# A change to a kernel

A Trainium2 kernel in Tile for eight cores. Each change is traced through the code before it is run; then its result is given, and at the end why.

## The inputs

From the reference program:

~~~python
kernel_name = 'mk_conv_preact_d2_conv_nchw64_d5a6e7'
~~~

The reference program's inputs, by name, type and shape, before any split over the cores:

~~~text
x: bfloat16 [8, 64, 256, 256]
L0_conv_w_LL: bfloat16 [64, 64]
L0_conv_b_LL: bfloat16 [64]
L0_conv_w_LH: bfloat16 [64, 64]
L0_conv_b_LH: bfloat16 [64]
L0_conv_w_HL: bfloat16 [64, 64]
L0_conv_b_HL: bfloat16 [64]
L0_conv_w_HH: bfloat16 [64, 64]
L0_conv_b_HH: bfloat16 [64]
L1_conv_weights1: bfloat16 [64, 64, 32, 32]
L1_conv_weights2: bfloat16 [64, 64, 32, 32]
~~~

## The kernel

This version passes the check below.

~~~python
import math
import ml_dtypes
import numpy as np
from concourse import bass, mybir
from concourse.libnrt import ArmIdentity
from concourse.kernels.custom_comms.operand import get_peer_info
_CORES = ("core_a", "core_b", "hbm")
_RANK_ARM = {a.logical: a for a in (ArmIdentity(k, n=128) for k in range(128))}
BF = mybir.dt.bfloat16
F32 = mybir.dt.float32
ALU = mybir.AluOpType
ACT = mybir.ActivationFunctionType
NB = 8
XR = 6
def input_shard_spec():
    return {
        "x": (None, None, _CORES, None),
        "L1_conv_weights1": (None, None, None, _CORES),
        "L1_conv_weights2": (None, None, None, _CORES),
    }
def _tables():
    n = np.arange(256)
    end = (n == 0) | (n == 255)
    eps_n = np.where(end, 1.0, 2.0)
    low = np.arange(32)
    kk = np.concatenate([low, 224 + low])
    eps_k = np.where((kk == 0) | (kk == 255), 1.0, 2.0)
    cos_l = np.cos(np.pi * n[:, None] * low[None, :] / 255.0)
    cos_k = np.cos(np.pi * n[:, None] * kk[None, :] / 255.0)
    dwf = eps_n[:, None] * cos_l
    dw = np.stack([dwf, dwf[n ^ 1]], 1).reshape(2, 128, 64).transpose(1, 0, 2)
    b01 = np.stack([dwf[0::2].sum(0), dwf[1::2].sum(0)])
    b3 = np.concatenate([-b01.sum(0, keepdims=True), b01]).reshape(3, 8, 4).transpose(0, 2, 1)
    b3 = np.repeat(b3[:, :, :, None], 16, 3).reshape(3, 512).astype(np.float32)
    dh = (eps_n[:, None] * cos_k).reshape(128, 2, 64)
    ck = (cos_k * eps_k[None, :]).T.reshape(2, 2, 16, 128, 2).transpose(1, 0, 2, 4, 3)
    cl = (cos_l * np.where(low == 0, 1.0, 2.0)[None, :]).T
    bf = ml_dtypes.bfloat16
    sgn = np.array([1.0, -1.0])
    mix = np.zeros((2, 64, 2, 2, 2, 64), np.float32)
    bc = np.zeros((4, 2, 3), np.float32)
    for s2 in range(2):
        for a in range(2):
            for eh in range(2):
                for ew in range(2):
                    mix[s2, :, a, eh, ew, :] = 0.25 * sgn[s2 * eh] * sgn[a * ew] * np.eye(64)
                    bc[2 * a + s2, eh, 1 + ew] = 0.5 * sgn[s2 * eh] * sgn[a * ew]
    w1 = np.zeros((128, 774), np.float32)
    w1[:, 0:512] = mix.reshape(128, 512)
    w1[:, 512:640] = np.eye(128)
    w1[:4, 640:646] = bc.reshape(4, 6)
    w2 = np.zeros((128, 640), np.float32)
    w1[:, 646:774] = dw.reshape(128, 128)
    w2[:, 0:128] = dh.reshape(128, 128)
    w2[:64, 128:384] = ck.reshape(64, 256)
    w2[:32, 384:640] = cl
    f = np.zeros((128, 132), np.float32)
    p = np.arange(128)
    f[:, 0:128] = ((p[:, None] % 64) // 2 == (p[None, :] % 64) // 2)
    for q in range(128):
        if q % 32 < 16:
            f[q, 128 + q % 2] = 1.0 / 32.0
            f[q, 130 + q % 2] = 1.0 / (32.0 * 4096.0)
    dc = np.zeros((8, 128, 1), np.float32)
    dc[0, :64, 0] = 510.0 * 510.0
    return w1.astype(bf), w2.astype(bf), f, dc, b3
def kernel(tc, ins, outs):
    nc = tc.nc
    out = outs[0]
    x = ins["x"]
    pid = nc.partition_id()
    t_w1, t_w2, t_f, t_dc, t_b3 = _tables()
    d_w1 = nc.inline_tensor(t_w1, name="tab_w1")
    d_w2 = nc.inline_tensor(t_w2, name="tab_w2")
    d_f = nc.inline_tensor(t_f, name="tab_f")
    d_b3 = nc.inline_tensor(t_b3, name="tab_b3")
    d_dc = nc.inline_tensor(t_dc, name="tab_dc")
    with (
        tc.tile_pool(name="cst", bufs=1) as cst,
        tc.tile_pool(name="wk", bufs=2) as wk,
        tc.tile_pool(name="one", bufs=1) as one,
        tc.tile_pool(name="pb", bufs=2, space=bass.MemoryType.PSUM) as pb,
        tc.tile_pool(name="ps", bufs=2, space=bass.MemoryType.PSUM) as ps,
    ):
        w1t = cst.tile([128, 774], BF, name="w1t")
        w2t = cst.tile([128, 640], BF, name="w2t")
        fc = cst.tile([128, 132], F32, name="fc")
        dcm = cst.tile([128, 1], F32, name="dcm")
        wl1 = cst.tile([128, 64, 128], BF, name="wl1")
        wm = cst.tile([128, 2, 128], F32, name="wm")
        wsum = cst.tile([128, 128], F32, name="wsum")
        bconst = cst.tile([128, 2], F32, name="bconst")
        wn = cst.tile([128, 2, 64], BF, name="wn")
        eps_t = cst.tile([128, 1], F32, name="eps_t")
        b4 = cst.tile([4, 64], BF, name="b4")
        csrc = cst.tile([1, 64], BF, name="csrc")
        cdst = cst.tile([8, NB, 64], BF, name="cdst")
        xb = [cst.tile([128, 16, 256], BF, name=f"xb{i}") for i in range(XR)]
        slots_d = cst.tile([128, 3, 4096], BF, name="slots_d")
        slots_x = [cst.tile([128, 4, 4096], BF, name=f"slots_x{i}") for i in range(2)]
        sg = [cst.tile([128, 2, 128], F32, name=f"sg{i}") for i in range(2)]
        yr = [cst.tile([128, 4, 2, 64], BF, name=f"yr{i}") for i in range(4)]
        b3 = cst.tile([3, 512], F32, name="b3")
        bc3 = cst.tile([3, 128], F32, name="bc3")
        mr3 = [cst.tile([128, 3], F32, name=f"mr3{i}") for i in range(2)]
        gall = [cst.tile([128, 16, 2, 64], BF, name=f"gall{i}") for i in range(3)]
        tz = [cst.tile([128, 64, 2, 2], BF, name=f"tz{i}") for i in range(2)]
        acc = [cst.tile([128, 2, 8], F32, name=f"acc{i}") for i in range(2)]
        mix = w1t[:, 0:512].rearrange("p (a e f) -> p a e f", a=2, e=2)
        idb = w1t[:, 512:640]
        bcf = w1t[0:4, 640:646].rearrange("p (h d) -> p h d", h=2)
        dw = w1t[:, 646:774].rearrange("p (c l) -> p c l", c=2)
        dh = w2t[:, 0:128].rearrange("p (d k) -> p d k", d=2)
        ck = w2t[0:64, 128:384].rearrange("p (d u) -> p d u", d=2)
        cl = w2t[:, 384:640]
        gm = fc[:, 0:128]
        wmode = wl1
        def load_x(b, n=1):
            t = xb[b % XR]
            s = 16 // n
            for j in range(n):
                for d in range(2):
                    nc.sync.dma_start(
                        out=t[64 * d : 64 * d + 64, s * j : s * j + s],
                        in_=x[b].rearrange("c (u d) w -> d c u w", d=2)[d][:, s * j : s * j + s],
                    )
        nc.gpsimd.memset(eps_t[:], 1e-5)
        warm = cst.tile([128, 1], F32, name="warm")
        nc.scalar.activation(out=warm[:], in_=eps_t[:], func=ACT.Sqrt)
        load_x(0, 2)
        for s, nm in enumerate("LL LH HL HH".split()):
            nc.gpsimd.dma_start(out=wn[64 * (s % 2) : 64 * (s % 2) + 64, s // 2], in_=ins["L0_conv_w_" + nm][:, :])
            nc.gpsimd.dma_start(out=b4[s : s + 1, :], in_=ins["L0_conv_b_" + nm][:].rearrange("(p o) -> p o", p=1))
        nc.gpsimd.dma_start(out=dcm[:], in_=d_dc[bass.ds(pid, 1), :, :].rearrange("r p o -> p (r o)"))
        nc.sync.dma_start(out=fc[:], in_=d_f[:, :])
        nc.sync.dma_start(out=w1t[:], in_=d_w1[:, :])
        nc.sync.dma_start(out=b3[:], in_=d_b3[:, :])
        load_x(1, 2)
        nc.sync.dma_start(out=w2t[:], in_=d_w2[:, :])
        def behind(ap):
            nc.sync.keepalive_nop([nc.sync.lower_ap(ap)])
        raw = [xb[XR - 2], xb[XR - 1]]
        prev = w2t[:]
        for o in range(2):
            for h, nm in enumerate(("L1_conv_weights1", "L1_conv_weights2")):
                behind(prev)
                prev = raw[o][64 * h : 64 * h + 64]
                nc.sync.dma_start(out=prev, in_=ins[nm][:, 32 * o : 32 * o + 32].rearrange("i o k l -> i o (k l)"))
        for b in range(2, XR - 2):
            for d in range(2):
                behind(prev)
                prev = xb[b][64 * d : 64 * d + 64]
                nc.sync.dma_start(out=prev, in_=x[b].rearrange("c (u d) w -> d c u w", d=2)[d])
        for i in range(2):
            nc.gpsimd.memset(tz[i][:], 0.0)
            nc.gpsimd.memset(acc[i][:], 0.0)
            nc.gpsimd.memset(mr3[i][:], 0.0)
        nc.gpsimd.memset(csrc[:], 0.0)
        for i in range(3):
            nc.vector.memset(gall[i][:], 0.0)
        recv = [t[:] for t in (slots_d, *slots_x, *sg, *yr, *gall, cdst)]
        with (
            tc.collective(replica_groups=[list(range(8))], shared_outs=recv, sems=10 * NB) as cc,
            tc.manual_schedule(engines={mybir.EngineType.PE, mybir.EngineType.DVE, mybir.EngineType.Activation, mybir.EngineType.Pool, mybir.EngineType.SP}),
        ):
            e1, e2, ey, e3, ec, ls, pd0, pd1, px0, px1 = (cc.sems[i * NB : (i + 1) * NB] for i in range(10))
            flight = []
            def stats_send(st, b, which, sem):
                pst = ps.tile([128, 512], F32, name="sm")
                nc.tensor.matmul(pst[0:2, 0:128], lhsT=st[:], rhs=gm, start=True, stop=True)
                so = wk.tile([2, 128], F32, name=f"so{which}")
                nc.vector.tensor_copy(out=so[:], in_=pst[0:2, 0:128])
                q = 32 * (b % 4)
                dst = sg[which][q : q + 16, b // 4, :]
                n = cc.remote_dma_broadcast_einops(dst, so[:], remote_sem=sem, repeat="R p f -> S (R p) f")
                cc.wait_inc(sem, n, acquire=[dst])
            def stats_recv(b, which):
                q = 32 * (b % 4)
                pst = ps.tile([128, 512], F32, name="sm")
                sel = fc[q : q + 16, 128 + 2 * which : 130 + 2 * which]
                nc.tensor.matmul(pst[:, 0:2], lhsT=sg[which][q : q + 16, b // 4, :], rhs=sel, start=True, stop=True)
                ms = wk.tile([128, 2], F32, name=f"ms{which}")
                nc.vector.tensor_copy(out=ms[:], in_=pst[:, 0:2])
                r = wk.tile([128, 1], F32, name=f"r{which}")
                nc.vector.scalar_tensor_tensor(out=r[:], in0=ms[:, 0:1], scalar=ms[:, 0:1], in1=ms[:, 1:2], op0=ALU.mult, op1=ALU.subtract)
                nc.vector.tensor_scalar(out=r[:], in0=r[:], scalar1=0.0, scalar2=None, op0=ALU.min)
                nc.scalar.activation(out=r[:], in_=r[:], func=ACT.Sqrt, bias=eps_t[:], scale=-1.0)
                nc.vector.reciprocal(out=r[:], in_=r[:])
                return ms, r
            def spectrum(b):
                t = xb[b % XR]
                sp = spec[b] = wk.tile([128, 2, 4, 8, 16], BF, name="spec", bufs=3)
                for uh in range(2):
                    xts = []
                    for wc in range(2):
                        xt = one.tile([128, 8, 128], BF, name="xt", bufs=4)
                        xts.append(xt)
                        pt = pb.tile([128, 8, 128], BF, name="pt")
                        for u in range(8):
                            nc.tensor.transpose(pt[:, u], t[:, 8 * uh + u, 128 * wc : 128 * wc + 128], idb)
                        if wc and b:
                            nc.vector.tensor_copy(out=xt[:], in_=pt[:])
                        else:
                            nc.scalar.copy(out=xt[:], in_=pt[:])
                        yield
                    pd_ = ps.tile([128, 512], F32, name="sm")
                    pv = pd_[:].rearrange("p (u f) -> p u f", u=8)
                    for u in range(8):
                        for wc in range(2):
                            nc.tensor.matmul(pv[:, u], lhsT=xts[wc][:, u, :], rhs=dw[:, wc], start=wc == 0, stop=wc == 1)
                    for i in range(2):
                        nc.scalar.copy(
                            out=sp[:, i, :, :, 8 * uh : 8 * uh + 8],
                            in_=pd_[:].rearrange("p (u t s j) -> p t j s u", u=8, t=2, s=8)[:, i])
                    yield
            def s1(b):
                t = xb[b % XR]
                st6 = wk.tile([128, 8, 6], F32, name="st6")
                for i in range(8):
                    nc.vector.bn_stats(out=st6[:, i, :], in_=t[:, 2 * i : 2 * i + 2, :].rearrange("p u w -> p (u w)"))
                    yield
                st = wk.tile([128, 2], F32, name="st1")
                nc.vector.bn_aggr(out=st[:], in_=st6[:].rearrange("p a b -> p (a b)"))
                nc.vector.scalar_tensor_tensor(out=st[:, 1:2], in0=st[:, 0:1], scalar=st[:, 0:1], in1=st[:, 1:2], op0=ALU.mult, op1=ALU.add)
                stats_send(st, b, 0, e1[b])
                yield
            def prep_weights():
                pst = ps.tile([128, 512], F32, name="sm")
                pw = pst[:, 0:256].rearrange("p (e h o) -> p e h o", e=2, h=2)
                for dy in range(2):
                    for eh in range(2):
                        for a in range(2):
                            nc.tensor.matmul(pw[64 * dy : 64 * dy + 64, :, eh ^ dy, :], lhsT=wn[:, a, :], rhs=mix[:, a, eh, :], start=a == 0, stop=a == 1)
                for h in range(2):
                    nc.tensor.matmul(pst[64 * h : 64 * h + 64, 256:258], lhsT=b4[:], rhs=bcf[:, h, 1:3], start=True, stop=True)
                    nc.tensor.matmul(pst[0:3, 384 + 64 * h : 448 + 64 * h], lhsT=bcf[:, h, :], rhs=b4[:], start=True, stop=True)
                nc.scalar.copy(out=wm[:].rearrange("p a b -> p (a b)"), in_=pst[:, 0:256])
                nc.scalar.copy(out=bconst[:], in_=pst[:, 256:258])
                nc.scalar.copy(out=bc3[:], in_=pst[0:3, 384:512])
                nc.gpsimd.tensor_tensor(out=wsum[:], in0=wm[:, 0], in1=wm[:, 1], op=ALU.add)
            def s2(b):
                t = xb[b % XR]
                ms, r = stats_recv(b, 0)
                yield
                a = wk.tile([128, 2, 128], BF, name="a")
                nc.vector.tensor_scalar(out=a[:], in0=wm[:], scalar1=r[:], scalar2=None, op0=ALU.mult)
                mr = mr3[b % 2]
                nc.vector.tensor_tensor(out=mr[:, 0:1], in0=ms[:, 0:1], in1=r[:], op=ALU.mult)
                pst = ps.tile([128, 512], F32, name="sm")
                nc.tensor.matmul(pst[:, 0:1], lhsT=wsum[:], rhs=mr[:, 0:1], start=True, stop=True)
                nc.tensor.matmul(pst[0:3, 128:256], lhsT=mr[:], rhs=wsum[:], start=True, stop=True)
                mwr = wk.tile([128, 1], F32, name="mwr")
                nc.vector.tensor_copy(out=mwr[:], in_=pst[:, 0:1])
                bias = wk.tile([128, 2], F32, name="bias")
                nc.vector.tensor_scalar(out=bias[:], in0=bconst[:], scalar1=mwr[:], scalar2=None, op0=ALU.subtract)
                row = wk.tile([3, 128], F32, name="row")
                nc.vector.tensor_tensor(out=row[:], in0=pst[0:3, 128:256], in1=bc3[:], op=ALU.add)
                ac = acc[b % 2]
                def group(g):
                    xv = t[:, 4 * g : 4 * g + 4, :].rearrange("p u (v d) -> p d u v", d=2)
                    bigs = [pb.tile([128, 512], F32, name="big", bufs=4) for _ in range(2)]
                    for dx in range(2):
                        for k in range(2):
                            nc.tensor.matmul(bigs[dx][:], lhsT=a[:, dx ^ k, :], rhs=xv[:, k], start=k == 0, stop=(k == 1 and dx == 0))
                        if dx:
                            nc.tensor.matmul(bigs[dx][:], lhsT=idb, rhs=xv[:, dx], start=False, stop=True)
                    for dx in range(2):
                        src = bigs[dx][:].rearrange("p (u v) -> p u v", u=4)
                        ao = ac[:, 0, 2 * g + dx : 2 * g + dx + 1]
                        if dx:
                            nc.scalar.activation(out=xv[:, dx], in_=src, func=ACT.Identity, bias=bias[:, dx : dx + 1], scale=1.0, accum_out=ao)
                        else:
                            nc.vector.scalar_tensor_tensor(out=xv[:, dx], in0=src, scalar=bias[:, dx : dx + 1], in1=xv[:, dx], op0=ALU.add, op1=ALU.add, accum_out=ao)
                def square(g):
                    junk = one.tile([128, 1024], BF, name="junk")
                    v = t[:, 4 * g : 4 * g + 4, :].rearrange("p u w -> p (u w)")
                    if b == 0 and g % 2:
                        nc.vector.scalar_tensor_tensor(out=junk[:], in0=v, scalar=1.0, in1=v, op0=ALU.mult, op1=ALU.mult, accum_out=ac[:, 1, g : g + 1])
                    else:
                        nc.scalar.activation(out=junk[:], in_=v, func=ACT.Square, accum_out=ac[:, 1, g : g + 1])
                yield
                group(0)
                yield
                group(1)
                square(0)
                yield
                sp = spec[b]
                py = ps.tile([128, 512], F32, name="sm")
                for j in range(4):
                    o = py[:, 128 * j : 128 * j + 128]
                    z0, z1 = (sp[:, i, j].rearrange("p s u -> p (s u)") for i in range(2))
                    nc.tensor.matmul(o, lhsT=z0, rhs=a[:, 0, :], start=True, stop=False)
                    nc.tensor.matmul(o, lhsT=z1, rhs=a[:, 1, :], start=False, stop=False)
                    nc.tensor.matmul(o, lhsT=z0, rhs=idb, start=False, stop=False)
                    nc.tensor.matmul(o, lhsT=b3[:, 128 * j : 128 * j + 128], rhs=row[:], start=False, stop=True)
                ys = wk.tile([128, 512], BF, name="ys")
                nc.vector.tensor_copy(out=ys[:], in_=py[:])
                n = cc.remote_dma_broadcast_einops(
                    yr[b % 4][:].rearrange("p j d o -> p (j d o)"), ys[:], remote_sem=ey[b],
                    rearrange="R (S u) f -> S (R u) f", sizes={"S": 8, "u": 16})
                cc.wait_inc(ey[b], n, acquire=[yr[b % 4][:]])
                square(1)
                yield
                group(2)
                yield
                group(3)
                square(2)
                yield
                square(3)
                st = wk.tile([128, 2], F32, name="st2")
                nc.vector.tensor_reduce(out=st[:], in_=ac[:], op=ALU.add, axis=mybir.AxisListType.X)
                stats_send(st, b, 1, e2[b])
                yield
            def s3(b):
                y = yr[b % 4]
                ms, r = stats_recv(b, 1)
                yield
                pst = ps.tile([128, 512], F32, name="sm")
                for l in range(4):
                    for h in range(2):
                        for d in range(2):
                            nc.tensor.matmul(
                                pst[64 * h : 64 * h + 64, 32 * l : 32 * l + 32],
                                lhsT=y[:, l, d, :], rhs=dh[:, d, 32 * h : 32 * h + 32],
                                start=d == 0, stop=d == 1)
                md = wk.tile([128, 1], F32, name="md")
                nc.vector.tensor_tensor(out=md[:], in0=ms[:, 0:1], in1=dcm[:], op=ALU.mult)
                z = tz[b % 2]
                zv = z[:].rearrange("p (k l) m h -> p k l m h", l=4)
                for h in range(2):
                    q = slice(64 * h, 64 * h + 64)
                    src = pst[q, 0:128].rearrange("p (l m k) -> p k l m", l=4, m=2)
                    nc.vector.tensor_scalar(out=zv[q, :, :, :, h], in0=src, scalar1=r[q], scalar2=None, op0=ALU.mult)
                nc.vector.tensor_scalar(out=z[0:64, 0, 0, 0:1], in0=pst[0:64, 0:1], scalar1=md[0:64], scalar2=r[0:64], op0=ALU.subtract, op1=ALU.mult)
                yield
                pf = ps.tile([128, 512], F32, name="sm")
                for m in range(64):
                    nc.tensor.matmul(pf[:, 4 * m : 4 * m + 4], lhsT=wmode[:, m, :], rhs=z[:, m].rearrange("p m h -> p (m h)"), start=True, stop=True)
                f = wk.tile([128, 4, 4, 16], BF, name="f")
                nc.vector.tensor_copy(out=f[:], in_=pf[:, 0:256].rearrange("p (k l j) -> p l j k", k=16, l=4))
                yield
                ptt = pb.tile([128, 8, 128], BF, name="pt")
                for l in range(4):
                    nc.tensor.transpose(ptt[0:64, l, :], f[:, l].rearrange("p j k -> p (j k)"), idb)
                ft = wk.tile([64, 4, 64], BF, name="ft")
                tv = ptt[:, 0:4, :].rearrange("p l (o m) -> p m l o", m=2)
                nc.vector.tensor_copy(out=ft[0:32], in_=tv[0:32, 0])
                nc.scalar.copy(out=ft[32:64], in_=tv[32:64, 1])
                yield
                pg = ps.tile([128, 512], F32, name="sm")
                gs = wk.tile([128, 2, 4, 64], BF, name="gs")
                for d in range(2):
                    nc.tensor.matmul(pg[:, 256 * d : 256 * d + 256], lhsT=ck[:, d, :], rhs=ft[:].rearrange("p l o -> p (l o)"), start=True, stop=True)
                nc.scalar.copy(out=gs[:, 0].rearrange("p l o -> p (l o)"), in_=pg[:, 0:256])
                nc.vector.tensor_copy(out=gs[:, 1].rearrange("p l o -> p (l o)"), in_=pg[:, 256:512])
                ga = gall[b % 3]
                if b:
                    nc.gpsimd.keepalive_nop([nc.gpsimd.lower_ap(gall[(b - 1) % 3][0:32])])
                if b >= 2:
                    nc.gpsimd.clobber_nop([nc.gpsimd.lower_ap(gall[(b + 1) % 3][0:32])])
                n = 0
                for d in range(2):
                    n += cc.remote_dma_broadcast_einops(
                        ga[0:32, :, d, :], gs[:, d], remote_sem=e3[b],
                        rearrange="R (S u) l o -> S (R l) u o", sizes={"S": 8, "u": 16})
                cc.wait_inc(e3[b], n, acquire=[ga[0:32]])
                yield
            def s4(b):
                t = xb[b % XR]
                ga = gall[b % 3]
                for g in range(4):
                    for h in range(2):
                        big = pb.tile([128, 2, 256], F32, name="big", bufs=4)
                        for i in range(2):
                            u = 4 * g + 2 * h + i
                            if h:
                                nc.tensor.matmul(big[:, i, :], lhsT=idb, rhs=t[:, u, :], start=True, stop=False)
                            nc.tensor.matmul(big[:, i, :], lhsT=ga[:, u].rearrange("p d o -> p (d o)"), rhs=cl, start=h == 0, stop=True)
                        dst = t[:, 4 * g + 2 * h : 4 * g + 2 * h + 2, :]
                        if h:
                            nc.scalar.copy(out=dst, in_=big[:])
                        else:
                            nc.vector.tensor_tensor(out=dst, in0=big[:], in1=dst, op=ALU.add)
                    yield
            def credit(b):
                nc.gpsimd.clobber_nop([nc.gpsimd.lower_ap(slots_d[:]), nc.gpsimd.lower_ap(slots_x[b % 2][:])])
                n = cc.remote_dma_broadcast_einops(cdst[:, b, :], csrc[:], remote_sem=ec[b], repeat="R p f -> S (R p) f")
                cc.wait_inc(ec[b], n, acquire=[cdst[:, b, :]])
                nc.gpsimd.clobber_nop([nc.gpsimd.lower_ap(cdst[:, b, :])])
            def write(b, src, r, u0, u1):
                us = 0.091 * (u1 - u0)
                for d in range(2):
                    ahead, k = 0.0, len(flight)
                    while k and ahead < 3.0:
                        k -= 1
                        ahead += flight[k][1]
                    if ahead >= 3.0 and k:
                        nc.sync.clobber_nop([nc.sync.lower_ap(flight[k - 1][0])])
                    dst = out[b].rearrange("o (r u d) w -> r d o u w", r=8, d=2)[r, d][:, u0:u1]
                    part = src[64 * d : 64 * d + 64]
                    flight.append((part, us))
                    nc.sync.dma_start(out=dst, in_=part, cond=pid == 0)
            def peer(base, r):
                return get_peer_info(_RANK_ARM[base + r].pa, _RANK_ARM[base].pa)
            def sent(b, r, base):
                cc.wait_inc(ls[b], 2 * peer(base, r).peer_dma_mask.bit_count(), acquire_for_writing=[xb[b % XR][:]], block_collective=True)
            def send(b, h):
                t = xb[b % XR]
                flat = t[:].rearrange("p u w -> p (u w)")
                sx = slots_x[b % 2]
                w = slice(2048 * h, 2048 * h + 2048)
                sd, px = (pd0, pd1)[h][b], (px0, px1)[h][b]
                for arm in tc.SwitchCoreId([mybir.EngineType.Pool], n=128):
                    r = arm.logical % 8
                    base = arm.logical - r
                    if r:
                        if h == 0 and b >= 2:
                            sent(b - 2, r, base)
                        p = peer(base, r)
                        dst, sem = (slots_d[:, r - 1, w], sd) if r < 4 else (sx[:, r - 4, w], px)
                        cc.remote_dma(dst, flat[:, w], remote_sem=sem, local_sem=ls[b], pid=p.peer_pid, routing_id=p.peer_routing_id, dma_engine_mask=p.peer_dma_mask)
                    else:
                        got = [sum(peer(base, q).peer_dma_mask.bit_count() for q in qs) for qs in (range(1, 4), range(4, 8))]
                        cc.wait_inc(sd, got[0], acquire=[slots_d[:, :, w]])
                        cc.wait_inc(px, got[1], acquire=[sx[:, :, w]])
            def writes(b):
                t = xb[b % XR]
                sx = slots_x[b % 2]
                def part(tile, i, h):
                    return tile[:, i, 2048 * h : 2048 * h + 2048].rearrange("p (u w) -> p u w", u=8)
                for h in range(2):
                    write(b, t[:, 8 * h : 8 * h + 8], 0, 8 * h, 8 * h + 8)
                for h in range(2):
                    for r in range(1, 4):
                        write(b, part(slots_d, r - 1, h), r, 8 * h, 8 * h + 8)
                    if b == 0:
                        for r in range(4, 8):
                            write(b, part(sx, r - 4, h), r, 8 * h, 8 * h + 8)
                if b:
                    for h in range(2):
                        for r in range(4, 8):
                            write(b, part(sx, r - 4, h), r, 8 * h, 8 * h + 8)
            spec = [None] * NB
            def spread():
                for o in range(2):
                    v = raw[o][:].rearrange("p u w -> p (u w)").rearrange("p (c q) -> p q c", q=64)
                    for i in range(8):
                        dst, src = wl1[:, 8 * i : 8 * i + 8, 64 * o : 64 * o + 64], v[:, 8 * i : 8 * i + 8]
                        if i % 2:
                            nc.scalar.copy(out=dst, in_=src)
                        else:
                            nc.gpsimd.tensor_copy(out=dst, in_=src)
                            yield
            def tail(b):
                if 2 <= b and b - 2 + XR < NB:
                    load_x(b - 2 + XR)
                writes(b)
            gens = {k: [f(b) for b in range(NB)] for k, f in (("bn", s1), ("sp", spectrum), ("s2", s2), ("s3", s3), ("s4", s4))}
            gens["sw"] = [spread()]
            def go(k, b, n=1):
                if b < len(gens[k]):
                    for _ in range(n):
                        next(gens[k][b], None)
            def slots(*rows):
                for row in rows:
                    for item in row:
                        if callable(item):
                            item()
                        else:
                            go(*item)
            go("bn", 0, 4)
            go("sp", 0, 2)
            go("bn", 0, 4)
            go("sp", 0, 3)
            go("bn", 0)
            prep_weights()
            go("sp", 0)
            slots(
                [("bn", 1), ("sp", 1)],
                [("bn", 1), ("sp", 1), ("sw", 0)],
                [("s2", 0), ("sw", 0)],
                [("s2", 0), ("sp", 1), ("sw", 0)],
                [("s2", 0), ("sw", 0)],
                [("s2", 0), ("bn", 1), ("sw", 0)],
                [("s2", 0), ("sp", 1)],
                [("s2", 0), ("bn", 1), ("sp", 1)],
                [("s2", 0), ("bn", 1), ("sw", 0)],
                [("s2", 0), ("bn", 1), ("sp", 1), ("sw", 0)],
                [("bn", 1, 3), ("sw", 0, 2)],
            )
            for b in range(XR - 2, XR):
                load_x(b)
            for b in range(NB):
                n = b + 1
                m = b + 2
                slots(
                    [("s2", n), ("sp", m), ("s3", b), ("bn", m)],
                    [("s3", b), ("s2", n), ("sp", m), ("bn", m)],
                    [("s3", b), ("s2", n), ("bn", m)],
                    [("s3", b), ("s2", n), ("sp", m), ("bn", m)],
                    [("s3", b), ("s2", n), ("bn", m)],
                    [("s2", n), ("sp", m), ("bn", m)],
                    [("s2", n), ("sp", m), ("bn", m)],
                    [("s4", b), ("bn", m, 2)],
                    [("s2", n), ("s4", b), (lambda: b and credit(b)), (lambda: send(b, 0)), ("sp", m)],
                    [("s4", b)],
                    [("s4", b), (lambda: send(b, 1)), (lambda: tail(b))],
                )
            for arm in tc.SwitchCoreId([mybir.EngineType.Pool], n=128):
                r = arm.logical % 8
                if r:
                    for b in range(NB - 2, NB):
                        sent(b, r, arm.logical - r)
~~~

## The check

Each version is built for the chip and then run in the instruction-level simulator with its race detector on. The run must end, and the outputs must be finite and agree with the reference within bounds. A version can fail by a data race, a semaphore race, a deadlock, NaN or inf, wrong values, a read of memory that it has not written, or a refusal by the build. The simulator fills memory that was never written with NaN and refuses most reads of bytes that still belong to an earlier tile. Tile gives a tile its slot at its first write; tiles of one tag take their slots in the order in which the code first writes them, while other ready work may be reordered; a deadlock over slots is found when the kernel is built. The race detector takes semaphore waits and drains, with what follows from them, as order. Queue order serves between TensorE's matmuls and transposes, except in the row-tile case below; on another engine it does not order a compute instruction's write after an earlier compute instruction's read, whatever the distance. It also counts as data races, when nothing orders them, two engines on one PSUM bank and 32-partition quadrant, reads included; two matmuls from different row tiles of one tiling mode into one bank and quadrant; and two Pool instructions in which different Q7 cores both read or both write the same 16 partitions, the cores being counted from each operand's start partition. A wait on an engine's compute instruction covers its earlier compute instructions. Most reads of SBUF or PSUM bytes last written under another tensor's name are refused, padding included.

## Change 1, to the kernel above

~~~diff
--- before.py
+++ after.py
@@ -29,51 +29,50 @@
     cos_k = np.cos(np.pi * n[:, None] * kk[None, :] / 255.0)
     dwf = eps_n[:, None] * cos_l
     dw = np.stack([dwf, dwf[n ^ 1]], 1).reshape(2, 128, 64).transpose(1, 0, 2)
-    b01 = np.stack([dwf[0::2].sum(0), dwf[1::2].sum(0)])
-    b3 = np.concatenate([-b01.sum(0, keepdims=True), b01]).reshape(3, 8, 4).transpose(0, 2, 1)
-    b3 = np.repeat(b3[:, :, :, None], 16, 3).reshape(3, 512).astype(np.float32)
     dh = (eps_n[:, None] * cos_k).reshape(128, 2, 64)
     ck = (cos_k * eps_k[None, :]).T.reshape(2, 2, 16, 128, 2).transpose(1, 0, 2, 4, 3)
     cl = (cos_l * np.where(low == 0, 1.0, 2.0)[None, :]).T
     bf = ml_dtypes.bfloat16
     sgn = np.array([1.0, -1.0])
     mix = np.zeros((2, 64, 2, 2, 2, 64), np.float32)
-    bc = np.zeros((4, 2, 3), np.float32)
+    bc = np.zeros((4, 2, 2), np.float32)
     for s2 in range(2):
         for a in range(2):
             for eh in range(2):
                 for ew in range(2):
                     mix[s2, :, a, eh, ew, :] = 0.25 * sgn[s2 * eh] * sgn[a * ew] * np.eye(64)
-                    bc[2 * a + s2, eh, 1 + ew] = 0.5 * sgn[s2 * eh] * sgn[a * ew]
+                    bc[2 * a + s2, eh, ew] = 0.5 * sgn[s2 * eh] * sgn[a * ew]
     w1 = np.zeros((128, 774), np.float32)
     w1[:, 0:512] = mix.reshape(128, 512)
     w1[:, 512:640] = np.eye(128)
-    w1[:4, 640:646] = bc.reshape(4, 6)
+    w1[:4, 640:644] = bc.reshape(4, 4)
     w2 = np.zeros((128, 640), np.float32)
     w1[:, 646:774] = dw.reshape(128, 128)
     w2[:, 0:128] = dh.reshape(128, 128)
     w2[:64, 128:384] = ck.reshape(64, 256)
     w2[:32, 384:640] = cl
-    f = np.zeros((128, 132), np.float32)
+    f = np.zeros((128, 260), np.float32)
     p = np.arange(128)
     f[:, 0:128] = ((p[:, None] % 64) // 2 == (p[None, :] % 64) // 2)
     for q in range(128):
         if q % 32 < 16:
             f[q, 128 + q % 2] = 1.0 / 32.0
             f[q, 130 + q % 2] = 1.0 / (32.0 * 4096.0)
-    dc = np.zeros((8, 128, 1), np.float32)
+    same = (p[:, None] % 64) == (p[None, :] % 64)
+    f[:, 132:260] = 255.0 * 255.0 * same * np.where((p[:, None] >= 64) & (p[None, :] >= 64), -1.0, 1.0)
+    dc = np.zeros((8, 128, 2), np.float32)
+    dc[0, :, 1] = 1.0
     dc[0, :64, 0] = 510.0 * 510.0
-    return w1.astype(bf), w2.astype(bf), f, dc, b3
+    return w1.astype(bf), w2.astype(bf), f, dc
 def kernel(tc, ins, outs):
     nc = tc.nc
     out = outs[0]
     x = ins["x"]
     pid = nc.partition_id()
-    t_w1, t_w2, t_f, t_dc, t_b3 = _tables()
+    t_w1, t_w2, t_f, t_dc = _tables()
     d_w1 = nc.inline_tensor(t_w1, name="tab_w1")
     d_w2 = nc.inline_tensor(t_w2, name="tab_w2")
     d_f = nc.inline_tensor(t_f, name="tab_f")
-    d_b3 = nc.inline_tensor(t_b3, name="tab_b3")
     d_dc = nc.inline_tensor(t_dc, name="tab_dc")
     with (
         tc.tile_pool(name="cst", bufs=1) as cst,
@@ -84,8 +83,8 @@
     ):
         w1t = cst.tile([128, 774], BF, name="w1t")
         w2t = cst.tile([128, 640], BF, name="w2t")
-        fc = cst.tile([128, 132], F32, name="fc")
-        dcm = cst.tile([128, 1], F32, name="dcm")
+        fc = cst.tile([128, 260], F32, name="fc")
+        dcm = cst.tile([128, 2], F32, name="dcm")
         wl1 = cst.tile([128, 64, 128], BF, name="wl1")
         wm = cst.tile([128, 2, 128], F32, name="wm")
         wsum = cst.tile([128, 128], F32, name="wsum")
@@ -100,15 +99,12 @@
         slots_x = [cst.tile([128, 4, 4096], BF, name=f"slots_x{i}") for i in range(2)]
         sg = [cst.tile([128, 2, 128], F32, name=f"sg{i}") for i in range(2)]
         yr = [cst.tile([128, 4, 2, 64], BF, name=f"yr{i}") for i in range(4)]
-        b3 = cst.tile([3, 512], F32, name="b3")
-        bc3 = cst.tile([3, 128], F32, name="bc3")
-        mr3 = [cst.tile([128, 3], F32, name=f"mr3{i}") for i in range(2)]
         gall = [cst.tile([128, 16, 2, 64], BF, name=f"gall{i}") for i in range(3)]
         tz = [cst.tile([128, 64, 2, 2], BF, name=f"tz{i}") for i in range(2)]
         acc = [cst.tile([128, 2, 8], F32, name=f"acc{i}") for i in range(2)]
         mix = w1t[:, 0:512].rearrange("p (a e f) -> p a e f", a=2, e=2)
         idb = w1t[:, 512:640]
-        bcf = w1t[0:4, 640:646].rearrange("p (h d) -> p h d", h=2)
+        bcf = w1t[0:4, 640:644].rearrange("p (h d) -> p h d", h=2)
         dw = w1t[:, 646:774].rearrange("p (c l) -> p c l", c=2)
         dh = w2t[:, 0:128].rearrange("p (d k) -> p d k", d=2)
         ck = w2t[0:64, 128:384].rearrange("p (d u) -> p d u", d=2)
@@ -134,7 +130,6 @@
         nc.gpsimd.dma_start(out=dcm[:], in_=d_dc[bass.ds(pid, 1), :, :].rearrange("r p o -> p (r o)"))
         nc.sync.dma_start(out=fc[:], in_=d_f[:, :])
         nc.sync.dma_start(out=w1t[:], in_=d_w1[:, :])
-        nc.sync.dma_start(out=b3[:], in_=d_b3[:, :])
         load_x(1, 2)
         nc.sync.dma_start(out=w2t[:], in_=d_w2[:, :])
         def behind(ap):
@@ -154,7 +149,6 @@
         for i in range(2):
             nc.gpsimd.memset(tz[i][:], 0.0)
             nc.gpsimd.memset(acc[i][:], 0.0)
-            nc.gpsimd.memset(mr3[i][:], 0.0)
         nc.gpsimd.memset(csrc[:], 0.0)
         for i in range(3):
             nc.vector.memset(gall[i][:], 0.0)
@@ -174,19 +168,28 @@
                 dst = sg[which][q : q + 16, b // 4, :]
                 n = cc.remote_dma_broadcast_einops(dst, so[:], remote_sem=sem, repeat="R p f -> S (R p) f")
                 cc.wait_inc(sem, n, acquire=[dst])
-            def stats_recv(b, which):
-                q = 32 * (b % 4)
+            def busy(dst, n):
+                for _ in range(n):
+                    nc.tensor.matmul(dst, lhsT=idb, rhs=w1t[:, 0:512], start=True, stop=True)
+            got = {}
+            def stats_recv(*what):
                 pst = ps.tile([128, 512], F32, name="sm")
-                sel = fc[q : q + 16, 128 + 2 * which : 130 + 2 * which]
-                nc.tensor.matmul(pst[:, 0:2], lhsT=sg[which][q : q + 16, b // 4, :], rhs=sel, start=True, stop=True)
-                ms = wk.tile([128, 2], F32, name=f"ms{which}")
-                nc.vector.tensor_copy(out=ms[:], in_=pst[:, 0:2])
-                r = wk.tile([128, 1], F32, name=f"r{which}")
-                nc.vector.scalar_tensor_tensor(out=r[:], in0=ms[:, 0:1], scalar=ms[:, 0:1], in1=ms[:, 1:2], op0=ALU.mult, op1=ALU.subtract)
-                nc.vector.tensor_scalar(out=r[:], in0=r[:], scalar1=0.0, scalar2=None, op0=ALU.min)
-                nc.scalar.activation(out=r[:], in_=r[:], func=ACT.Sqrt, bias=eps_t[:], scale=-1.0)
-                nc.vector.reciprocal(out=r[:], in_=r[:])
-                return ms, r
+                n = len(what)
+                ms = wk.tile([128, n, 2], F32, name=f"ms{n}", bufs=3)
+                r = wk.tile([128, n], F32, name=f"r{n}", bufs=3)
+                for i, (b, which) in enumerate(what):
+                    q = 32 * (b % 4)
+                    sel = fc[q : q + 16, 128 + 2 * which : 130 + 2 * which]
+                    nc.tensor.matmul(pst[:, 2 * i : 2 * i + 2], lhsT=sg[which][q : q + 16, b // 4, :], rhs=sel, start=True, stop=True)
+                    got[b, which] = (ms[:, i, 0:1], r[:, i : i + 1])
+                nc.vector.tensor_copy(out=ms[:].rearrange("p n s -> p (n s)"), in_=pst[:, 0 : 2 * n])
+                nc.vector.tensor_tensor(out=r[:], in0=ms[:, :, 0], in1=ms[:, :, 0], op=ALU.mult)
+                nc.vector.tensor_tensor(out=r[:], in0=r[:], in1=ms[:, :, 1], op=ALU.min)
+                nc.vector.tensor_tensor(out=r[:], in0=ms[:, :, 1], in1=r[:], op=ALU.subtract)
+                nc.scalar.activation(out=r[:], in_=r[:], func=ACT.Sqrt, bias=eps_t[:], scale=1.0)
+                def finish():
+                    nc.vector.reciprocal(out=r[:], in_=r[:])
+                return finish
             def spectrum(b):
                 t = xb[b % XR]
                 sp = spec[b] = wk.tile([128, 2, 4, 8, 16], BF, name="spec", bufs=3)
@@ -232,29 +235,24 @@
                         for a in range(2):
                             nc.tensor.matmul(pw[64 * dy : 64 * dy + 64, :, eh ^ dy, :], lhsT=wn[:, a, :], rhs=mix[:, a, eh, :], start=a == 0, stop=a == 1)
                 for h in range(2):
-                    nc.tensor.matmul(pst[64 * h : 64 * h + 64, 256:258], lhsT=b4[:], rhs=bcf[:, h, 1:3], start=True, stop=True)
-                    nc.tensor.matmul(pst[0:3, 384 + 64 * h : 448 + 64 * h], lhsT=bcf[:, h, :], rhs=b4[:], start=True, stop=True)
+                    nc.tensor.matmul(pst[64 * h : 64 * h + 64, 256:258], lhsT=b4[:], rhs=bcf[:, h, :], start=True, stop=True)
                 nc.scalar.copy(out=wm[:].rearrange("p a b -> p (a b)"), in_=pst[:, 0:256])
                 nc.scalar.copy(out=bconst[:], in_=pst[:, 256:258])
-                nc.scalar.copy(out=bc3[:], in_=pst[0:3, 384:512])
                 nc.gpsimd.tensor_tensor(out=wsum[:], in0=wm[:, 0], in1=wm[:, 1], op=ALU.add)
             def s2(b):
                 t = xb[b % XR]
-                ms, r = stats_recv(b, 0)
-                yield
+                mean, r = got[b, 0]
                 a = wk.tile([128, 2, 128], BF, name="a")
-                nc.vector.tensor_scalar(out=a[:], in0=wm[:], scalar1=r[:], scalar2=None, op0=ALU.mult)
-                mr = mr3[b % 2]
-                nc.vector.tensor_tensor(out=mr[:, 0:1], in0=ms[:, 0:1], in1=r[:], op=ALU.mult)
+                nc.vector.tensor_scalar(out=a[:], in0=wm[:], scalar1=r, scalar2=None, op0=ALU.mult)
+                mr = wk.tile([128, 1], F32, name="mr")
+                nc.vector.tensor_tensor(out=mr[:], in0=mean, in1=r, op=ALU.mult)
+                yield
                 pst = ps.tile([128, 512], F32, name="sm")
-                nc.tensor.matmul(pst[:, 0:1], lhsT=wsum[:], rhs=mr[:, 0:1], start=True, stop=True)
-                nc.tensor.matmul(pst[0:3, 128:256], lhsT=mr[:], rhs=wsum[:], start=True, stop=True)
+                nc.tensor.matmul(pst[:, 0:1], lhsT=wsum[:], rhs=mr[:], start=True, stop=True)
                 mwr = wk.tile([128, 1], F32, name="mwr")
                 nc.vector.tensor_copy(out=mwr[:], in_=pst[:, 0:1])
                 bias = wk.tile([128, 2], F32, name="bias")
                 nc.vector.tensor_scalar(out=bias[:], in0=bconst[:], scalar1=mwr[:], scalar2=None, op0=ALU.subtract)
-                row = wk.tile([3, 128], F32, name="row")
-                nc.vector.tensor_tensor(out=row[:], in0=pst[0:3, 128:256], in1=bc3[:], op=ALU.add)
                 ac = acc[b % 2]
                 def group(g):
                     xv = t[:, 4 * g : 4 * g + 4, :].rearrange("p u (v d) -> p d u v", d=2)
@@ -291,8 +289,7 @@
                     z0, z1 = (sp[:, i, j].rearrange("p s u -> p (s u)") for i in range(2))
                     nc.tensor.matmul(o, lhsT=z0, rhs=a[:, 0, :], start=True, stop=False)
                     nc.tensor.matmul(o, lhsT=z1, rhs=a[:, 1, :], start=False, stop=False)
-                    nc.tensor.matmul(o, lhsT=z0, rhs=idb, start=False, stop=False)
-                    nc.tensor.matmul(o, lhsT=b3[:, 128 * j : 128 * j + 128], rhs=row[:], start=False, stop=True)
+                    nc.tensor.matmul(o, lhsT=z0, rhs=idb, start=False, stop=True)
                 ys = wk.tile([128, 512], BF, name="ys")
                 nc.vector.tensor_copy(out=ys[:], in_=py[:])
                 n = cc.remote_dma_broadcast_einops(
@@ -302,6 +299,11 @@
                 square(1)
                 yield
                 group(2)
+                pst = ps.tile([128, 512], F32, name="sm")
+                for dx in range(2):
+                    nc.tensor.matmul(pst[:, 0:1], lhsT=fc[:, 132:260], rhs=bias[:, dx : dx + 1], start=dx == 0, stop=dx == 1)
+                corr[b] = wk.tile([128, 1], F32, name="corr", bufs=3)
+                nc.vector.tensor_scalar(out=corr[b][:], in0=pst[:, 0:1], scalar1=dcm[:, 1:2], scalar2=None, op0=ALU.mult)
                 yield
                 group(3)
                 square(2)
@@ -313,8 +315,7 @@
                 yield
             def s3(b):
                 y = yr[b % 4]
-                ms, r = stats_recv(b, 1)
-                yield
+                mean, r = got[b, 1]
                 pst = ps.tile([128, 512], F32, name="sm")
                 for l in range(4):
                     for h in range(2):
@@ -324,16 +325,19 @@
                                 lhsT=y[:, l, d, :], rhs=dh[:, d, 32 * h : 32 * h + 32],
                                 start=d == 0, stop=d == 1)
                 md = wk.tile([128, 1], F32, name="md")
-                nc.vector.tensor_tensor(out=md[:], in0=ms[:, 0:1], in1=dcm[:], op=ALU.mult)
+                nc.vector.scalar_tensor_tensor(out=md[:], in0=mean, scalar=dcm[:, 0:1], in1=corr[b][:], op0=ALU.mult, op1=ALU.subtract)
                 z = tz[b % 2]
                 zv = z[:].rearrange("p (k l) m h -> p k l m h", l=4)
                 for h in range(2):
                     q = slice(64 * h, 64 * h + 64)
                     src = pst[q, 0:128].rearrange("p (l m k) -> p k l m", l=4, m=2)
                     nc.vector.tensor_scalar(out=zv[q, :, :, :, h], in0=src, scalar1=r[q], scalar2=None, op0=ALU.mult)
-                nc.vector.tensor_scalar(out=z[0:64, 0, 0, 0:1], in0=pst[0:64, 0:1], scalar1=md[0:64], scalar2=r[0:64], op0=ALU.subtract, op1=ALU.mult)
+                for h, (m, mm, c) in enumerate(((0, 0, 0), (60, 1, 31))):
+                    q = slice(64 * h, 64 * h + 64)
+                    nc.vector.tensor_scalar(out=z[q, m, mm, h : h + 1], in0=pst[q, c : c + 1], scalar1=md[q], scalar2=r[q], op0=ALU.subtract, op1=ALU.mult)
                 yield
                 pf = ps.tile([128, 512], F32, name="sm")
+                busy(pf[:], 3)
                 for m in range(64):
                     nc.tensor.matmul(pf[:, 4 * m : 4 * m + 4], lhsT=wmode[:, m, :], rhs=z[:, m].rearrange("p m h -> p (m h)"), start=True, stop=True)
                 f = wk.tile([128, 4, 4, 16], BF, name="f")
@@ -348,6 +352,7 @@
                 nc.scalar.copy(out=ft[32:64], in_=tv[32:64, 1])
                 yield
                 pg = ps.tile([128, 512], F32, name="sm")
+                busy(pg[:], 2)
                 gs = wk.tile([128, 2, 4, 64], BF, name="gs")
                 for d in range(2):
                     nc.tensor.matmul(pg[:, 256 * d : 256 * d + 256], lhsT=ck[:, d, :], rhs=ft[:].rearrange("p l o -> p (l o)"), start=True, stop=True)
@@ -441,6 +446,7 @@
                         for r in range(4, 8):
                             write(b, part(sx, r - 4, h), r, 8 * h, 8 * h + 8)
             spec = [None] * NB
+            corr = [None] * NB
             def spread():
                 for o in range(2):
                     v = raw[o][:].rearrange("p u w -> p (u w)").rearrange("p (c q) -> p q c", q=64)
@@ -468,39 +474,39 @@
                             item()
                         else:
                             go(*item)
-            go("bn", 0, 4)
-            go("sp", 0, 2)
-            go("bn", 0, 4)
-            go("sp", 0, 3)
-            go("bn", 0)
+            fin = []
+            def get(*what):
+                def f():
+                    fin.append(stats_recv(*what))
+                return f
+            def done():
+                fin.pop()()
             prep_weights()
-            go("sp", 0)
             slots(
-                [("bn", 1), ("sp", 1)],
-                [("bn", 1), ("sp", 1), ("sw", 0)],
-                [("s2", 0), ("sw", 0)],
-                [("s2", 0), ("sp", 1), ("sw", 0)],
-                [("s2", 0), ("sw", 0)],
-                [("s2", 0), ("bn", 1), ("sw", 0)],
-                [("s2", 0), ("sp", 1)],
+                [("bn", 0, 4), ("sp", 0, 2), ("bn", 0, 5)],
+                [("sp", 0, 3), ("bn", 1, 2), get((0, 0)), done, ("s2", 0), ("sp", 0)],
+                [("sw", 0, 4), ("s2", 0), ("bn", 1)],
+                [("s2", 0), ("bn", 1)],
+                [("s2", 0), ("sw", 0), ("sp", 1)],
                 [("s2", 0), ("bn", 1), ("sp", 1)],
-                [("s2", 0), ("bn", 1), ("sw", 0)],
-                [("s2", 0), ("bn", 1), ("sp", 1), ("sw", 0)],
-                [("bn", 1, 3), ("sw", 0, 2)],
+                [("s2", 0), ("bn", 1), ("sp", 1)],
+                [("s2", 0), ("bn", 1, 2), ("sw", 0), ("sp", 1), ("bn", 1)],
+                [("s2", 0), ("sp", 1, 2), ("sw", 0, 3)],
             )
             for b in range(XR - 2, XR):
                 load_x(b)
             for b in range(NB):
                 n = b + 1
                 m = b + 2
+                both = get((b, 1), (n, 0)) if n < NB else get((b, 1))
                 slots(
-                    [("s2", n), ("sp", m), ("s3", b), ("bn", m)],
-                    [("s3", b), ("s2", n), ("sp", m), ("bn", m)],
-                    [("s3", b), ("s2", n), ("bn", m)],
-                    [("s3", b), ("s2", n), ("sp", m), ("bn", m)],
-                    [("s3", b), ("s2", n), ("bn", m)],
-                    [("s2", n), ("sp", m), ("bn", m)],
-                    [("s2", n), ("sp", m), ("bn", m)],
+                    [("sp", m), both, ("bn", m), done, ("s3", b), ("s2", n)],
+                    [("sp", m), ("bn", m), ("s2", n)],
+                    [("s3", b), ("bn", m), ("s2", n)],
+                    [("s3", b), ("sp", m), ("bn", m), ("s2", n)],
+                    [("s3", b), ("bn", m), ("s2", n)],
+                    [("sp", m), ("bn", m), ("s2", n)],
+                    [("sp", m), ("bn", m), ("s2", n)],
                     [("s4", b), ("bn", m, 2)],
                     [("s2", n), ("s4", b), (lambda: b and credit(b)), (lambda: send(b, 0)), ("sp", m)],
                     [("s4", b)],
~~~

### Trace

**Step 1. The hunks, in order.**
- `_tables`: the b3 table goes, `bc` narrows to (4,2,2), `f` grows to 260 columns with a ±255² matrix, and `dc` gets a second column.
- Tiles: `fc` becomes [128,260] and `dcm` [128,2]; `b3`, `bc3` and `mr3` go with their DMA and memsets; `bcf` reads 640:644.
- `busy` is new. `stats_recv(*what)` handles one or two statistics in one `sm` PSUM tile, with `ms{n}`, `r{n}` at `bufs=3`, results in `got`, and a deferred `finish`.
- `prep_weights`: the row form is dropped.
- `s2`: reads `got`, drops the row matmuls, and adds `corr[b]` in the group 2 trip.
- `s3`: reads `got`, `md` takes `corr`, two patched columns, and `busy` on `pf` and `pg`.
- Schedule: the prologue and the loop rows are rewritten, with `get`/`done`.

**Step 2. Is the new bias algebra equal to the old?** The old row was b01[dx]·bconst minus the b01 sum times mwr, which is b01[dx]·bias[dx] summed over dx. Over even n, eps sums to 1+2·127 = 255, and the same over odd n. For 0<l<32 both parity sums vanish, so only l=0 survives. Along H a two-valued pattern reaches only k=0 (255(b0+b1)) and k=255 (255(b0−b1)). The matrix gives +255² everywhere, and −255² where both p≥64, so outputs below 64 hold the k=0 term and those above the k=255 term. The algebra agrees.

**Step 3. Are the patched columns right?** k=255 is kk index 63, so h=1 and local index 31. Column c=31 splits under `"p (l m k)"` as l=0, m=1, k=15. In z the first index is 4·15+0=60, with mm=1, which matches `(60, 1, 31)`. `md` is mean·510²−corr below partition 64 and −corr above, since `dcm[64:,0]` is 0. `(pst − md)·r` adds the correction. Other cores have both `dcm` columns zero, so their patch rewrites the same value. Only core 0 holds l=0 (l = 4s+j). The values hold.

**Step 4. Are the new tables written before use?** `fc` and `dcm` are loaded whole by their DMAs; `bcf` 640:644 is within `w1t`. `corr[b]` is set in the sixth trip of `s2(b)`. `s3(b)` runs later: for b=0 the prologue gives `s2(0)` eight trips, and for n the loop gives rows 1 to 7 and 9, also eight. Closed by `corr[b] = wk.tile(...)`.

**Step 5. Do the generators still finish?** `s1` needs 9 trips: `bn 1` gets 2+1+1+1+1+2+1 = 9, and the loop gives 7+2 = 9. `spectrum` needs 6: `sp 0` 2+3+1, `sp 1` 1+1+1+1+2, loop rows 1, 2, 4, 6, 7, 9. `s3` needs 4 for its four stages: rows 1, 3, 4, 5. `spread` needs 9: 4+1+1+3. So e1[n] is sent in row 8 of the previous turn (`bn 1` in the prologue for n=1), and e2[b] in row 9, before `both`. No wait stands before its send in program order.

**Step 6. The two statistics in one PSUM tile.** The lines are `q = 32 * (b % 4)` and `nc.tensor.matmul(pst[:, 2 * i : 2 * i + 2], lhsT=sg[which][q : q + 16, b // 4, :], rhs=sel, start=True, stop=True)`. At b=0, `both = get((0, 1), (1, 0))`:
- i=0 has q=0: operands on partitions 0–15, output `pst[:, 0:2]` on all 128 partitions.
- i=1 has q=32: operands on partitions 32–47, output `pst[:, 2:4]`, also on all 128 partitions.

K=16 fits a 32-row tile, and the Trainium skill's tensor engine page says the row position follows the operands' start partition. So the two matmuls sit in row tiles 0 and 32 of one mode. `pst` is one [128,512] F32 tile of 2 KiB, a single bank, so both write the same bank in all four quadrants. The first start's clear has no numerical effect here, since each matmul is a complete group.

**Step 7. Does something order that pair?** Between the matmuls the loop body only records `got[b, which]`; the `tensor_copy` that reads PSUM comes after both. Any wait the second carries is for the broadcast into `sg[0]` (e1[1]), which is met by the sends of this core and its peers. That send path goes through an earlier statistics matmul, not through the matmul of i=0, so it does not imply that one has finished. Both are on the TensorE queue, and Tile gives such a pair queue order only, which does not serve across row tiles. The PSUM page of the Trainium skill states that different row tiles may not access one bank at the same time and that software must synchronise them.

**Step 8. Did the earlier form have this pair?** Each call there took its own `pst` and issued one matmul; the next use of that slot had to wait for the reader's copy. At b=3 the new pair has q=96 and q=0; at b=6 it has q=64 and q=96. All seven double calls, b=0 to 6, have different row tiles. At b=7 and for `get((0, 0))` there is only one matmul.

**Step 9. `busy`.** `busy(pf[:], 3)` writes 128×512 in full-array matmuls with `lhsT=idb`, K=128; the 64 `wmode` matmuls are K=128 too, so queue order serves. In `pg`, `ck` has K=64 at partition 0: another tiling mode and not a second row tile of the same mode. The results are overwritten with `start=True` over columns 0–511. `pf` columns 256–511 are never read. No fault is found here.

**Step 10. The remaining operands.** `ms[:, :, 0]` is a strided SBUF read, legal on VectorE. The variance is m2 − min(mean², m2) ≥ 0, with eps added before the square root, so no NaN arises. `reciprocal` in `done` comes before `s3` and `s2` read `r`. `corr` has one PSUM input and an SBUF pointer scalar. Slots: `ms2` and `r2` are replaced only three turns later. The `got` inside `send` is local to that function. `mr` in `wk` is fully written before its matmul. Space shrinks or grows by some hundred bytes.

**Step 11. Weighing.** The algebra, trip counts and slots close. What stays open is the pair in `stats_recv`: two row tiles, one bank, the same quadrants, no wait between, met at the first loop turn on every schedule. The forecast is a data race on PSUM, reported at `both` for b=0.

Verdict before the run: it fails with a data race (chance of passing: 6 in 100).

### Result

The version failed with a data race.

~~~text
concourse.bass_interp.WorkerRaceCondition: Worker process crashed during simulation: 1 (exit code 1), 3 (exit code 1), 4 (exit code 1), 6 (exit code 1), 7 (exit code 1)
Worker 1 raised bass_rust.PsumBankConflict: PSUM bank conflict (core 0): PE WRITE(sm_545) and the earlier PE WRITE(sm_545) both use PSUM bank 6, partitions 0-31, and nothing orders them: the earlier instruction is PE instruction #364 and engine PE is only synchronized with PE instructions through #315. PSUM collision: two Tensor Engine matmuls from different row tiles (stationary operands at SBUF partitions 0 and 32, tiling mode 32x128) write the same PSUM bank quadrant (partitions 0-127 and 0-127) without ordering. The PE array runs different row tiles of one tiling mode concurrently; on trn2 [cut]
Prior Instruction I-548 :  PE Matmult wait:S[DMAHOSTGEN0_88]>=32 out=[dt.float32@sm_545_set:[[512, 128], [1, 2]]] in=[dt.float32@fc_118_set+130:[[260, 16], [1, 2]], dt.float32@sg1_139_set:[[256, 16], [1, 128]]] start_tensor_calc=True stop_tensor_calc=True tile_size=(32, 128) tile_position=(0, 0)  update:S[PE_88]++1 layer=timed_kernel
Current Instruction I-549 :  PE Matmult wait:S[DMAHOSTGEN3_88]>=16 out=[dt.float32@sm_545_set+2:[[512, 128], [1, 2]]] in=[dt.float32@fc_118_set+8448:[[260, 16], [1, 2]], dt.float32@sg0_138_set+8192:[[256, 16], [1, 128]]] start_tensor_calc=True stop_tensor_calc=True tile_size=(32, 128) tile_position=(32, 0)  update:S[PE_88]++1 layer=timed_kernel
Prior Instruction Traceback:
File "kernel.py", line 502, in kernel
slots(
File "kernel.py", line 474, in slots
item()
File "kernel.py", line 480, in f
fin.append(stats_recv(*what))
File "kernel.py", line 183, in stats_recv
nc.tensor.matmul(pst[:, 2 * i : 2 * i + 2], lhsT=sg[wh
~~~

## Trying a fix

Step 7 found this fault: I-548 (row tile 0, `sg1_139`) and I-549 (row tile 32, `sg0_138`) both write `sm_545` in bank 6, with PE synchronized only through #315. They are `(0, 1)` and `(1, 0)`; each needs its own PSUM tile.

~~~diff
--- before.py
+++ after.py
@@ -174,5 +174,4 @@
             got = {}
             def stats_recv(*what):
-                pst = ps.tile([128, 512], F32, name="sm")
                 n = len(what)
                 ms = wk.tile([128, n, 2], F32, name=f"ms{n}", bufs=3)
@@ -181,7 +180,8 @@
                     q = 32 * (b % 4)
                     sel = fc[q : q + 16, 128 + 2 * which : 130 + 2 * which]
-                    nc.tensor.matmul(pst[:, 2 * i : 2 * i + 2], lhsT=sg[which][q : q + 16, b // 4, :], rhs=sel, start=True, stop=True)
+                    pst = ps.tile([128, 512], F32, name="sm")
+                    nc.tensor.matmul(pst[:, 0:2], lhsT=sg[which][q : q + 16, b // 4, :], rhs=sel, start=True, stop=True)
+                    nc.vector.tensor_copy(out=ms[:, i, :], in_=pst[:, 0:2])
                     got[b, which] = (ms[:, i, 0:1], r[:, i : i + 1])
-                nc.vector.tensor_copy(out=ms[:].rearrange("p n s -> p (n s)"), in_=pst[:, 0 : 2 * n])
                 nc.vector.tensor_tensor(out=r[:], in0=ms[:, :, 0], in1=ms[:, :, 0], op=ALU.mult)
                 nc.vector.tensor_tensor(out=r[:], in0=r[:], in1=ms[:, :, 1], op=ALU.min)
~~~

The two `sm` slots put the pair in different banks, and a later tile in either slot waits for the copy of the earlier one. PSUM stays at eight banks: two for `pt`, four for `big`, two for `sm`. Each copy directly follows its matmul, so no slot deadlock should arise, and together the copies fill `ms` before its reads. The joint arithmetic and deferred `finish` remain. The main risk is a fault elsewhere in the new schedule that the first loop turn hid. Chance of passing: 85 in 100.

The patched version passed the check.

The pass confirms that the patch cures the fault and that the rewritten schedule runs to its end in the simulator; the patched version was not run on a chip. The two matmuls may still overlap, now in separate banks, so no order is added between them. Given up are the shared PSUM tile and the single evacuating copy: a double call now takes both `sm` slots and two copies. The code shows no second place to mend.

## Why change 1 failed

The deciding rule is in the message and in the Trainium skill's PSUM page: queue order does not serve different row tiles on one bank. Before the change each call issued one such matmul into its own `sm` tile, and slot reuse waited for the reader. On a chip the sums are at risk: for such pairs the page measured error 1004 at 4 or more fp32 columns per matmul and silently wrong sums at 1-2, and each write here is 2 columns wide.

The trace in hindsight. Steps 6 and 7 decided it, and both hold. Two side remarks are inexact and do not touch the verdict. Step 10's "some hundred bytes" is wrong, since dropping `b3` alone frees 512·4 = 2048 bytes per partition against 512 more for `fc`. Step 2's "everywhere" holds only where `same` is set, that is for equal channels modulo 64. The message leaves steps 2 to 5, 9 and 10 untested in the failing version, but the patched version passed with the algebra, the trip counts and `busy` unchanged, so the closures on these hold in the simulator. Step 8's later pairs at b=1 to 6 were never run in one shared tile; the patched version ran them in separate ones.

To carry over. When separate matmuls are merged into one PSUM tile, compare the start partitions of their operands. With K of 32 or less, starts in different 32-row groups are different row tiles; with K of 33 to 64 the same holds for starts in different 64-row halves. Two matmuls from different row tiles of one tiling mode that write one bank and 32-partition quadrant need a wait or an explicit drain between them, or outputs that do not share a bank and quadrant, as in separate PSUM tiles.
